# A change to a kernel

A Trainium2 kernel in raw Bass. Each change is traced through the code before it is run; then its result is given, and at the end why.

## The inputs

The reference program's inputs, by name, type and shape:

~~~text
x: float32 [12500, 64]
src: int32 [400000]
dst: int32 [400000]
edge_attr_64: float32 [400000, 64]
L0_gnn_W_lin: float32 [64, 64]
L0_gnn_b_lin: float32 [64]
L0_gnn_W1_agg: float32 [64, 16]
L0_gnn_W1_root: float32 [64, 16]
L0_gnn_b1: float32 [16]
L0_gnn_W2_agg: float32 [16, 64]
L0_gnn_W2_root: float32 [16, 64]
L0_gnn_b2: float32 [64]
L1_gnn_Wn: float32 [64, 64]
L1_gnn_bn: float32 [64]
L1_gnn_We1: float32 [64, 64]
L1_gnn_be1: float32 [64]
L1_gnn_We2: float32 [64, 64]
L1_gnn_be2: float32 [64]
L1_gnn_Wc: float32 [64, 64]
L1_gnn_bc: float32 [64]
L1_gnn_Wp: float32 [64, 64]
L1_gnn_bp: float32 [64]
~~~

## The kernel

This version passes the check below. Parts that the changes do not touch are left out, as marked.

~~~python
import concourse.bass as bass
import concourse.mybir as mybir
from contextlib import ExitStack
F32 = mybir.dt.float32
F32R = mybir.dt.float32r
I32 = mybir.dt.int32
BF16 = mybir.dt.bfloat16
F16 = mybir.dt.float16
ALU = mybir.AluOpType
ACT = mybir.ActivationFunctionType
AX = mybir.AxisListType
P = 128
V = 12500
E = 400000
F = 64
H = 16
LOG2 = 0.6931471805599453
EPS = 1e-5
SLOTS = 25
EB = P * SLOTS
NB = E // EB
PAIRS = (SLOTS + 1) // 2
HALVES = ((0, 13), (13, SLOTS))
GROUPS = ((0, 4), (4, 7), (7, 10), (10, 13))
NG = len(GROUPS)
WIN = 128
NW = -(-V // WIN)
VP = NW * WIN
ACC = V - 1 + WIN
NQ = NW
VN = P * NQ
NPAIR = NQ // 2
XCUT = (0, 8, 24, 40, NPAIR)
ACUT = (0, 24, NPAIR)
BCUT = (0, 30, 60, 90, NQ)
CQ = 7
PCUT = (0, 14, 42, 70, NQ)
NPACK = NQ // CQ
GQ = 8
NGQ = -(-NQ // GQ)
HALF = VN // 2
DQ = 7
ND = NQ // DQ
DN = DQ * F
assert NB * EB == E and VN <= ACC and NPACK * CQ == NQ
ROW0 = 4 * H
HI, MID, ONES, LO = 0, H, 2 * H, 3 * H
SIZE = (3, 3, 3, 2)
SEL = sum(SIZE)
NGR = len(SIZE)
AT = (0, 3, 6, 9)
BANK0 = (0, 3, 0, 3)
HI2 = 4
HI1 = 25
PR = 125
# ... lines 56 to 61 stand in the diff
HALF_BANK = (0, 1, 6)
GLOW = 7
GHIGH = NQ // GLOW
GHALF = GHIGH // 2
assert GLOW * GHIGH == NQ and GHALF * F <= 512
def gnn_kernel(nc, x, xw, src, src_sel, src_gate, dst_all, edge_t, W_linT, b_lin, W1_agg, W1_root, b1, W2_parts, W2_diag, WnT, bn, We1T, be1,
               We2T, be2, WcT, bc, WpT, bp, out):
    ctx = ExitStack()
    with ctx:
        def sb(name, shape, dt=F32):
            return ctx.enter_context(nc.sbuf_tensor(name, shape, dt))
        def pb(name, shape):
            return ctx.enter_context(nc.psum_tensor(name, shape, F32))
        def sem(name):
            return ctx.enter_context(nc.semaphore(name))
# ... lines 77 to 85 left out
        def nodes(t):
            return t.rearrange("(p q) c -> p q c", q=NQ)
# ... lines 88 to 90 left out
        ident = sb("ident", [P, P])
        iota_i = sb("iota_i", [P, P], I32)
        iota_row = sb("iota_row", [P, WIN])
        iota_half = sb("iota_half", [P, WIN], BF16)
        win_base_i = sb("win_base_i", [P, NW + 1], I32)
        win_base = sb("win_base", [P, NW + 1])
        upto = sb("upto", [P, P])
        add_parts = sb("add_parts", [P, H + 1])
        ones_row = sb("ones_row", [1, P])
        ones_blk = sb("ones_blk", [F, P])
        ones_all = sb("ones_all", [NB, P])
        w_linT = sb("w_linT", [F, F])
        w1_both = sb("w1_both", [F, 2 * H])
        c_lin = sb("c_lin", [F, 1])
        r_b1 = sb("r_b1", [1, H])
# ... lines 106 to 112 stand in the diff
        bn_all = sb("bn_all", [P, F])
        bp_all = sb("bp_all", [P, F])
        wc = sb("wc", [P, F])
        wp_2 = sb("wp_2", [P, F])
        we2 = sb("we2", [F, F])
        we1_2 = sb("we1_2", [P, P])
        we2_2 = sb("we2_2", [P, P])
        c_be1 = sb("c_be1", [P, 1])
        n_be1 = sb("n_be1", [P, 1])
        c_bc = sb("c_bc", [P, 1])
        n_bc = sb("n_bc", [P, 1])
        bc_off = sb("bc_off", [P, 1])
        be1_off = sb("be1_off", [F, 1])
        be1_wide = sb("be1_wide", [F, P])
        bc_wide = sb("bc_wide", [F, P])
        r_be2 = sb("r_be2", [1, F])
        be2_wide = sb("be2_wide", [P, 8 * F])
        dst_f = sb("dst_f", [P, NB, SLOTS])
        ext_t = sb("ext_t", [NB, 2, 2])
        ext_i = sb("ext_i", [NB, 2], I32)
        win_lo = sb("win_lo", [NB, 2])
        win_hi = sb("win_hi", [NB, 2])
        win_n = sb("win_n", [NB, 2])
# ... lines 136 to 138 left out
        big = sb("big", [P, 2, SLOTS * F])
# ... lines 140 to 146 left out
        gate_hi = sb("gate_hi", [P, NB, GSEL])
# ... lines 148 to 153 left out
        spare = sb("spare", [P, NPACK * P])
# ... lines 155 to 158 left out
        picked = mid.enter_context(nc.sbuf_tensor("picked", [P, SEL, H], F32))
        root = mid.enter_context(nc.sbuf_tensor("root", [P, NQ, H], F32))
        h1_deg = mid.enter_context(nc.sbuf_tensor("h1_deg", [P, NQ, H + 1], F32))
        deg = mid.enter_context(nc.sbuf_tensor("deg", [P, NQ], F32))
        split_sb = mid.enter_context(nc.sbuf_tensor("split_sb", [P, 2, HI1 * HI2, H], F32R))
        banks = pb("banks", [P, 8 * 512])
        bank = [banks[:, i * 512:(i + 1) * 512] for i in range(8)]
        waited = sem("waited")
        weights_in = sem("weights_in")
        first_in = sem("first_in")
        dst_in = sem("dst_in")
        iotas = sem("iotas")
        consts = sem("consts")
        small = sem("small")
        sel_src_in = sem("sel_src_in")
        sel_rows = sem("sel_rows")
        gate_src_in = sem("gate_src_in")
        most_made = sem("most_made")
        most_psum = sem("most_psum")
        gate_keys = sem("gate_keys")
        sel_out = sem("sel_out")
# ... lines 180 to 189 stand in the diff
        a_p1 = sem("a_p1")
        a_store = sem("a_store")
        loads = [(w_linT[:, :], W_linT), (w1_both[:, 0:H], W1_agg), (w1_both[:, H:2 * H], W1_root), (c_lin[:, :], b_lin),
                 (r_b1[:, :], b1), (we2[:, :], We2T), (r_be2[:, :], be2),
                 (c_be1[0:F, :], be1), (c_be1[F:P, :], be1), (c_bc[0:F, :], bc), (c_bc[F:P, :], bc),
                 (w2_parts[:, :], W2_parts), (w2_diag[:, :], W2_diag), (wc[0:F, :], WcT), (wc[F:P, :], WcT),
                 (wp_2[0:F, :], WpT), (wp_2[F:P, :], WpT),
                 (bn_all[:, :], bn.to_broadcast([P, F])), (bp_all[:, :], bp.to_broadcast([P, F]))]
        corners = [(we1_2[0:F, 0:F], We1T), (we1_2[F:P, F:P], We1T),
                   (we2_2[0:F, 0:F], We2T), (we2_2[F:P, F:P], We2T),
                   (wn_2[0:F, 0:F], WnT), (wn_2[F:P, F:P], WnT)]
        FIRST = 5
        ALL_IN = 16 * (len(loads) - FIRST + len(corners))
        def table_tiles(tiles, tag, most):
            tab = tiles.enter_context(nc.sbuf_tensor(f"{tag}_tab", [P, NQ, ROW0], BF16))
            low = tiles.enter_context(nc.sbuf_tensor(f"{tag}_low", [P, most, H], F32))
            return tab, low
        def table_rows(dve, v, rows, low_n, made):
            def part(at):
                return rows[..., at:at + H]
            dve.drain()
            dve.tensor_copy(part(HI), v)
            dve.drain()
            dve.tensor_tensor(low_n, v, part(HI), ALU.subtract)
            dve.drain()
            dve.tensor_copy(part(MID), low_n)
            dve.drain()
            dve.tensor_tensor(part(LO), low_n, part(MID), ALU.subtract).then_inc(made, 1)
        SB = SEL * P
        sel_src_i = big[0:NB, 0, 0:SB].bitcast(I32)
        sel_x_i = big[0:NB, 1, 0:SB].bitcast(I32)
        sel_p_i, sel_low_i = [hot[d][:, :, :].rearrange("p j w -> p (j w)")[0:NB, 0:SB].bitcast(I32) for d in range(2)]
        assert SB <= SLOTS * F and SB <= (HALVES[1][1] - HALVES[1][0]) * WIN
        tiles = ExitStack()
        base_diag = tiles.enter_context(nc.sbuf_tensor("base_diag", [NB, 2, NB], F32))
        win_row = tiles.enter_context(nc.sbuf_tensor("win_row", [1, 2, NB], F32))
# ... lines 226 to 235 stand in the diff
        most_1 = tiles.enter_context(nc.sbuf_tensor("most_1", [1, 1], F32))
# ... lines 237 to 244 stand in the diff
        a_out = banks[:, 0:NQ * 2 * H].rearrange("p (i w c) -> p w i c", w=2, c=2 * H)
        def halves(t):
            return t.rearrange("p (w i) c -> p w i c", w=2)
# ... lines 248 to 262 stand in the diff
                for tile, dram in corners:
                    sp.dma_start(tile, dram).then_inc(weights_in, 16)
                sp.wait_ge(sel_rows, 1)
                sp.dma_start(sel_dram, sel_row[:, :, :].rearrange("n k c -> n (k c)")).then_inc(sel_out, 16)
                for c in range(2):
                    cuts = [(w * NPAIR + ACUT[c], w * NPAIR + ACUT[c + 1]) for w in range(2)]
                    sp.wait_ge(a_p1, c + 1)
                    for a, b in cuts:
                        sp.dma_start(p1_full_v[:, a:b, :], p1_n[:, a:b, :]).then_inc(a_store, 16)
# ... lines 272 to 274 left out
                sp.wait_ge(gate_keys, 1)
                sp.dma_start(gate_dram, gate_row[:, :]).then_inc(sel_out, 16)
# ... lines 277 to 279 left out
            def _(pool):
                pool.memset(ident[:, :], 0.0)
                pool.memset(upto[:, :], 1.0)
# ... lines 283 to 292 left out
                pool.iota(win_base_i[:, :], pattern=[[WIN, NW + 1]], base=0, channel_multiplier=0).then_inc(iotas, 1)
                pool.wait_ge(iotas, 1)
                pool.affine_select(out=ident[:, :], in_=ident[:, :], compare_op=ALU.not_equal, fill=1.0,
                                   base=0, pattern=[[-1, P]], channel_multiplier=1)
                pool.affine_select(out=upto[:, :], in_=upto[:, :], compare_op=ALU.is_ge, fill=0.0,
# ... lines 298 to 302 left out
                pool.iota(digit_i[:, 0].rearrange("p h (b c) -> p h b c", c=4), pattern=[[-1, HI2], [0, 8], [1, 4]],
                          base=0, channel_multiplier=0)
                pool.iota(digit_i[:, 1].rearrange("p h (b c d) -> p h b c d", c=4, d=4),
                          pattern=[[-1, HI2], [0, 2], [1, 4], [0, 4]], base=0, channel_multiplier=0)
                pool.iota(digit_i[:, 2].rearrange("p h (b c) -> p h b c", c=16), pattern=[[-1, HI2], [1, 2], [0, 16]],
                          base=0, channel_multiplier=0)
                for part in (HI, MID, LO, ROW0 + HI, ROW0 + MID, ROW0 + LO):
                    pool.affine_select(out=add_parts[:, 0:H], in_=add_parts[:, 0:H], compare_op=ALU.not_equal,
                                       fill=1.0, base=-part, pattern=[[-1, H]], channel_multiplier=1)
                    pool.drain()
                for ones in (ONES, ROW0 + ONES):
                    pool.affine_select(out=add_parts[:, H:H + 1], in_=add_parts[:, H:H + 1], compare_op=ALU.not_equal,
# ... lines 315 to 320 stand in the diff
                    act.dma_start(tile, dram).then_inc(first_in, 16)
                act.wait_ge(iotas, 1)
                act.copy(acc[:, :], zero_col[:, :].to_broadcast([P, ACC]))
# ... lines 324 to 331 stand in the diff
                for w in range(2):
                    pe.matmul(bank[7][w * F:(w + 1) * F, 0:2 * H], w_linT[:, :], w1_both[:, :], start=True, stop=True)
# ... lines 334 to 372 stand in the diff
                dve.tensor_copy(iota_row[:, :], iota_i[:, :])
# ... lines 374 to 398 stand in the diff
                    dve.drain()
# ... lines 400 to 452 stand in the diff
                    dve.scalar_tensor_tensor(away[:, :, :], digit_i[:, k], ident[:, PR + k:PR + k + 1], away[:, :, :],
# ... lines 454 to 469 stand in the diff
                dve.tensor_scalar(bc_off[:, :], c_bc[:, :], -LOG2, None, ALU.add)
# ... lines 471 to 511 stand in the diff
            if not with_first:
                return since, to, None
            first = eng.value_load(visits[0:1, bass.ds(n + (4 + h) * NB, 1)], min_val=0, max_val=V - 1)
            return since, to, first
        def pick_phase(tag, table, full, buf, hots, tiles):
            bufs = len(buf)
            took = SLOTS - SEL
            low_hot = [tiles.enter_context(nc.sbuf_tensor(f"{tag}_low_hot{gr}", [P, HI2, SIZE[gr] * P], F32R))
                       for gr in range(NGR)]
            key_off = tiles.enter_context(nc.sbuf_tensor(f"{tag}_key_off", [P, HI2, max(SIZE) * P], F16))
            key_in = [tiles.enter_context(nc.sbuf_tensor(f"{tag}_key_in{u}", [P, SEL * P], F16)) for u in range(2)]
# ... lines 523 to 544 left out
            with nc.Block() as block:
# ... lines 546 to 616 left out
                def _(pe):
# ... lines 618 to 620 left out
                    def pick(gr, n):
                        pe.wait_ge(low_made, NGR * n + gr + 1)
                        pe.wait_ge(pick_taken, NGR * n + gr + 1)
                        for k in range(SIZE[gr]):
                            e = slice(k * P, (k + 1) * P)
                            o = bank[BANK0[gr] + k][:, 0:PICK]
                            for h in range(HI2):
                                for part in range(2):
                                    last = pe.matmul(o, low_hot[gr][:, h, e],
                                                     split_sb[:, part, h * HI1:(h + 1) * HI1, :],
                                                     start=(h == 0 and part == 0), stop=(h == HI2 - 1 and part == 1))
                        last.then_inc(pick_psum, 1)
                    def add_up(h, n, g, u):
                        a, b = HALVES[h]
                        since, to, _ = windows(pe, n, h, False)
# ... lines 636 to 640 left out
                        with pe.Fori(since, to) as visit:
                            pe.wait_ge(acc_added[h], visit + 1)
                            pe.wait_ge(hot_made[h], visit + 1)
                            for j in range(a, b):
                                c = (j % 2) * ROW0
                                last = pe.matmul(sums[h][c:c + ROW0, :], buf[u][:, j, :], hots[h][:, j - a, :],
                                                 start=(j < a + 2), stop=(j >= b - 2))
                            last.then_inc(hot_used[h], 1)
# ... lines 649 to 667 left out
                def _(dve):
                    def split_table():
# ... lines 670 to 672 left out
                        for h in range(2):
# ... lines 674 to 679 left out
                            dve.tensor_tensor(rests[:, at], full_in[h], top, ALU.subtract).then_inc(split_made, 1)
# ... lines 681 to 686 left out
                    def parts(u):
# ... lines 688 to 695 left out
                        dve.tensor_tensor(o[:, :, LO:LO + H], rest[:, :, :], o[:, :, MID:MID + H],
                                          ALU.subtract).then_inc(msgs_made, 1)
# ... lines 698 to 709 left out
                    def half(h, n, since, to, first):
                        with dve.Fori(since, to) as visit:
# ... lines 712 to 719 left out
                            a_w = acc[:, bass.ds(start, WIN)]
                            dve.tensor_tensor(a_w, a_w, sums[h], ALU.add).then_inc(acc_added[h], 1)
                    def body(n, g, u):
                        since, to, first = windows(dve, n, 0, True)
# ... lines 724 to 728 left out
                        since, to, first = windows(dve, n, 1, True)
# ... lines 730 to 748 left out
        def gate_phase(tag, table, buf, hots, tiles):
# ... lines 750 to 764 left out
            low_hot = [tiles.enter_context(nc.sbuf_tensor(f"{tag}_low_hot{s}", [P, GLOW, P], F32R)) for s in range(GSEL)]
# ... lines 766 to 795 left out
            with nc.Block() as block:
                @block.sync
                def _(sp):
# ... lines 799 to 804 left out
                    def keys_ahead(n, u):
                        sp.wait_ge(low_made, GSEL * n + GSEL)
# ... lines 807 to 839 left out
                def _(pe):
# ... lines 841 to 850 left out
                    def second_layer(n):
                        for q, (a, b) in enumerate(GROUPS):
                            pe.wait_ge(s1_made, NG * n + q + 1)
                            for k in range(a, b):
                                last = pe.matmul(pZ[q][:, (k - a) * P:(k - a + 1) * P], s1[:, k * P:(k + 1) * P],
                                                 we2_2[:, :], start=True, stop=True)
                            last.then_inc(z2_psum, 1)
                    def pick(n, s):
                        pe.wait_ge(low_made, GSEL * n + s + 1)
                        for c in range(2):
                            half = 2 * s + c
                            o = bank[HALF_BANK[half % 3]][:, 0:GHALF * F]
                            pe.wait_ge(pick_taken, 2 * GSEL * n + half + 1)
                            for h in range(GLOW):
                                for part in range(2):
                                    last = pe.matmul(o, low_hot[s][:, h, :],
                                                     hn_split[:, part, h * GHIGH + c * GHALF:h * GHIGH + (c + 1) * GHALF, :],
                                                     start=(h == 0 and part == 0), stop=(h == GLOW - 1 and part == 1))
                            last.then_inc(pick_psum, 1)
                    def add_up(h, n, u):
                        a, b = HALVES[h]
                        since, to, _ = windows(pe, n, h, False)
# ... lines 873 to 875 left out
                        with pe.Fori(since, to) as visit:
                            pe.wait_ge(acc_added[h], visit + 1)
                            pe.wait_ge(hot_made[h], visit + 1)
                            for j in range(a, b):
                                c = (j % 2) * F
                                last = pe.matmul(sums[h][c:c + F, :], buf[u][:, j, 0:F], hots[h][:, j - a, :],
                                                 start=(j < a + 2), stop=(j >= b - 2))
                            last.then_inc(hot_used[h], 1)
# ... lines 884 to 911 left out
                def _(act):
                    act.preload_act_table_set("natural_log_exp_and_others")
                    def log_of(o, in_, bias, made):
# ... lines 915 to 921 left out
                        act.activation(o, o, ACT.Ln, bias=1.0).then_inc(made, 1)
# ... lines 923 to 934 left out
                    def low_hots(n, s, turn, u):
# ... lines 936 to 939 left out
                        if not isinstance(n, int) or n > 0:
                            act.wait_ge(pick_psum, 2 * GSEL * n + 2 * (s + 1 - GSEL))
# ... lines 942 to 966 left out
                def _(dve):
# ... lines 968 to 973 left out
                    def first_activation(n):
                        for q in range(NG):
                            cs, w = cols_of(q)
                            dve.wait_ge(log1_made, NG * n + q + 1)
                            dve.scalar_tensor_tensor(s1[:, cs], pZ[q][:, 0:w], n_be1[:, :], lg1[:, cs],
                                                     ALU.max, ALU.add).then_inc(s1_made, 1)
                    def second_values(n):
                        for q in range(NG):
                            cs, w = cols_of(q)
                            dve.wait_ge(z2_psum, NG * n + q + 1)
                            dve.tensor_tensor(u_e[:, cs], pZ[q][:, 0:w], be2_wide[:, 0:w],
                                              ALU.add).then_inc(u_made, 1)
# ... lines 986 to 991 left out
                    def take(n, s, u):
# ... lines 993 to 999 left out
                        for c in range(2):
# ... lines 1001 to 1003 left out
                            dve.wait_ge(pick_psum, 2 * GSEL * n + half + 1)
                            dve.tensor_tensor(masked[:, :, c * GHALF:(c + 1) * GHALF], found, mine,
                                              ALU.mult).then_inc(pick_taken, 1)
                        dve.drain()
                        dve.tensor_reduce(buf[u][:, took + s, :], masked[:, :, :], AX.X, ALU.add)
                    def make_hot(h, n, window, used):
# ... lines 1010 to 1012 left out
                        dve.scalar_tensor_tensor(
# ... lines 1014 to 1016 left out
                            ALU.subtract, ALU.is_equal).then_inc(hot_made[h], 1)
                    def half(h, n, since, to, first):
                        with dve.Fori(since, to) as visit:
# ... lines 1020 to 1027 left out
                            a_w = acc[:, bass.ds(start, WIN)]
                            dve.tensor_tensor(a_w, a_w, sums[h], ALU.add).then_inc(acc_added[h], 1)
                    def gate_messages(n, g, u):
# ... lines 1031 to 1034 left out
                        dve.scalar_tensor_tensor(h, gate_e[:, 0:SLOTS * F], -LOG2, h, ALU.add,
                                                 ALU.mult).then_inc(gated, 1)
# ... lines 1037 to 1079 left out
        tiles = ExitStack()
        tab, low = table_tiles(tiles, "b", BCUT[1])
# ... lines 1082 to 1088 left out
        with nc.Block() as block:
            @block.tensor
            def _(pe):
                for c in range(NBC):
# ... lines 1093 to 1095 left out
                    last.then_inc(b_psum, 1)
# ... lines 1097 to 1100 left out
                last.then_inc(b_hdT_psum, 1)
            @block.vector
            def _(dve):
                def pre(c):
# ... lines 1105 to 1114 left out
                    dve.tensor_tensor(root[:, a:b, :], mean[:, 0:b - a, :], root[:, a:b, :], ALU.add).then_inc(b_pre, 1)
# ... lines 1116 to 1134 left out
            def _(pool):
                pool.memset(tab[:, :, ONES:LO], 1.0).then_inc(b_ones, 1)
                for c in range(NBC):
# ... lines 1138 to 1140 left out
                    pool.tensor_tensor(h1_deg[:, a:b, 0:H], root[:, a:b, :],
                                       deg[:, a:b].unsqueeze(2).to_broadcast([P, b - a, H]), ALU.mult).then_inc(b_hd, 1)
            @block.sync
            def _(sp):
                sp.wait_ge(b_ones, 1)
                for c in range(NBC):
                    a, b = BCUT[c], BCUT[c + 1]
                    sp.wait_ge(b_h, c + 1)
                    sp.dma_start(h1_full_v[:, a:b, :], root[:, a:b, :]).then_inc(b_store, 16)
# ... lines 1150 to 1176 left out
        tiles = ExitStack()
        def norm_tiles(tag):
            def one(name, shape):
                return tiles.enter_context(nc.sbuf_tensor(f"{tag}_{name}", shape, F32))
# ... lines 1181 to 1186 left out
        x1T = [tiles.enter_context(nc.sbuf_tensor(f"x1T{b}", [P, GQ * F], F32)) for b in range(2)]
# ... lines 1188 to 1196 left out
        def center(dve, k, made):
# ... lines 1198 to 1202 left out
            dve.tensor_tensor(y, y, per_node(st_mean, 0, CQ), ALU.subtract).then_inc(made, 1)
        with nc.Block() as block:
            @block.tensor
            def _(pe):
                for k in range(NPACK):
# ... lines 1208 to 1214 left out
                    last.then_inc(c_psum, 1)
                def turn(g):
# ... lines 1217 to 1223 left out
                    last.then_inc(f_xT_psum, 1)
# ... lines 1225 to 1354 left out
        tiles = ctx.enter_context(ExitStack())
# ... lines 1356 to 1527 left out
~~~

## The check

Each version is built for the chip and then run in the instruction-level simulator with its race detector on. The run must end, and the outputs must be finite and agree with the reference within bounds. A version can fail by a data race, a semaphore race, a deadlock, NaN or inf, wrong values, a read of memory that it has not written, or a refusal by the build. The simulator fills memory that was never written with NaN and refuses most reads of bytes that still belong to an earlier tile.

## Change 1, to the kernel above

~~~diff
--- before.py
+++ after.py
@@ -56,6 +56,7 @@
 DIGITS = 3
 PICK = HI1 * H
 TOP12 = -4096
+WHOLE = 1.5 * 2.0 ** 23
 BIG = 2.0 ** 126
 assert PR * HI1 * HI2 == V and PR + DIGITS == P and HI1 <= HI2 ** DIGITS and PICK <= 512
 GSEL = 3
@@ -106,7 +107,7 @@
         w1_pair = sb("w1_pair", [P, 4 * H])
         zero_col = sb("zero_col", [P, 1])
         bias_1 = sb("bias_1", [1, 2 * H])
-        bias_wide = sb("bias_wide", [1, 16, 2 * H])
+        bias_all = sb("bias_all", [P, 2 * H])
         w2_parts = sb("w2_parts", [2 * ROW0, F])
         w2_diag = sb("w2_diag", [CQ * (H + 1), CQ * F])
         wn_2 = sb("wn_2", [P, P])
@@ -180,10 +181,14 @@
         ext_psum = sem("ext_psum")
         ext_sb = sem("ext_sb")
         visit_psum = sem("visit_psum")
+        be2_made = sem("be2_made")
         be2_psum = sem("be2_psum")
         a_x_in = [sem(f"a_x_in{k}") for k in range(4)]
         a_w_psum = sem("a_w_psum")
         a_w = sem("a_w")
+        a_bias_psum = sem("a_bias_psum")
+        a_bias = sem("a_bias")
+        a_raw = sem("a_raw")
         a_psum = sem("a_psum")
         a_tab = sem("a_tab")
         a_root = sem("a_root")
@@ -226,10 +231,13 @@
         dst_ext = tiles.enter_context(nc.sbuf_tensor("dst_ext", [P, 4, NB], F32))
         sel_row = tiles.enter_context(nc.sbuf_tensor("sel_row", [NB, 1 + DIGITS, SB], F16))
         gate_row = tiles.enter_context(nc.sbuf_tensor("gate_row", [NB, GSEL * P], F16))
-        gate_src_i, gate_p_i = [
-            h1_deg[:, :, :].rearrange("p n c -> p (n c)")[:, k * 2 * GSEL * P:(k + 1) * 2 * GSEL * P]
-            .bitcast(I32).rearrange("p (s c) -> p s c", s=2) for k in range(2)]
-        gate_q_i = big[:, 1, 0:2 * GSEL * P].bitcast(I32).rearrange("p (s c) -> p s c", s=2)
+        gate_src_i = h1_deg[:, :, :].rearrange("p n c -> p (n c)")[:, 0:2 * GSEL * P].bitcast(I32).rearrange(
+            "p (s c) -> p s c", s=2)
+        gate_f = h1_deg[:, :, :].rearrange("p n c -> p (n c)")[:, 2 * GSEL * P:4 * GSEL * P].rearrange(
+            "p (s c) -> p s c", s=2)
+        gate_p, gate_q = [spare[:, k * 2 * GSEL * P:(k + 1) * 2 * GSEL * P].rearrange("p (s c) -> p s c", s=2)
+                          for k in range(2)]
+        gate_h = tiles.enter_context(nc.sbuf_tensor("gate_h", [P, 2, GSEL * P], F32))
         digit_i = tiles.enter_context(nc.sbuf_tensor("digit_i", [P, DIGITS, HI2, 32], I32))
         ends = tiles.enter_context(nc.sbuf_tensor("ends", [P, 4], F32))
         most = tiles.enter_context(nc.sbuf_tensor("most", [P, 1], F32))
@@ -237,8 +245,6 @@
         below = tiles.enter_context(nc.sbuf_tensor("below", [P, 1], F32))
         away = tiles.enter_context(nc.sbuf_tensor("away", [P, HI2, 32], F32))
         tab, low = table_tiles(tiles, "a", 2 * (NPAIR - ACUT[1]))
-        gate_h_i = low[:, :, :].rearrange("p n f -> p (n f)")[:, 0:2 * GSEL * P].bitcast(I32).rearrange(
-            "p (s c) -> p s c", s=2)
         p1_n = tiles.enter_context(nc.sbuf_tensor("p1_n", [P, NQ, H], F32))
         x_pair = tiles.enter_context(nc.sbuf_tensor("x_pair", [P, NPAIR * P], F32))
         x_w = x_pair[:, :]
@@ -248,15 +254,14 @@
         with nc.Block() as block:
             @block.sync
             def _(sp):
+                sp.dma_start(sel_src_i, src_sel).then_inc(sel_src_in, 16)
                 for k in range(4):
                     sp.dma_start(x_w[:, XCUT[k] * P:XCUT[k + 1] * P], xw[:, XCUT[k] * P:XCUT[k + 1] * P]
                                  ).then_inc(a_x_in[k], 16)
                     if k == 1:
-                        sp.dma_start(sel_src_i, src_sel).then_inc(sel_src_in, 16)
-                        sp.dma_start(gate_src_i[:, :, :], src_gate).then_inc(gate_src_in, 16)
-                    if k == 2:
                         sp.dma_start(dst_f[:, :, :].rearrange("p n j -> p (n j)").bitcast(I32), dst_all
                                      ).then_inc(dst_in, 16)
+                sp.dma_start(gate_src_i[:, :, :], src_gate).then_inc(gate_src_in, 16)
                 for tile, dram in loads[FIRST:]:
                     sp.dma_start(tile, dram).then_inc(weights_in, 16)
                 sp.wait_ge(iotas, 1)
@@ -315,6 +320,36 @@
                                        fill=1.0, base=-ones, pattern=[[0, 1]], channel_multiplier=1)
                     pool.drain()
                 pool.sem_inc(consts, 1)
+                pool.wait_ge(a_bias, 1)
+                for c in range(2):
+                    a, b = ACUT[c], ACUT[c + 1]
+                    for k, (t, done) in enumerate(((p1_n, a_p1), (root, a_root))):
+                        v = halves(t[:, :, :])[:, :, a:b, :]
+                        pool.wait_ge(a_raw, 2 * c + k + 1)
+                        pool.tensor_tensor(v, v, bias_all[:, k * H:(k + 1) * H].unsqueeze(1).unsqueeze(1).to_broadcast(
+                            [P, 2, b - a, H]), ALU.add).then_inc(done, 1)
+                pool.wait_ge(gate_src_in, 16)
+                pool.tensor_copy(gate_f[:, :, :], gate_src_i[:, :, :])
+                pool.drain()
+                def whole_part(to, v, d):
+                    pool.tensor_scalar(to, v, 1.0 / d, -0.5 * (d - 1) / d, ALU.mult, ALU.add)
+                    for by in (WHOLE, -WHOLE):
+                        pool.drain()
+                        pool.tensor_scalar(to, to, by, None, ALU.add)
+                    pool.drain()
+                whole_part(gate_p[:, :, :], gate_f[:, :, :], NQ)
+                pool.tensor_scalar(gate_q[:, :, :], gate_p[:, :, :], -float(NQ), None, ALU.mult)
+                pool.drain()
+                pool.tensor_tensor(gate_q[:, :, :], gate_q[:, :, :], gate_f[:, :, :], ALU.add)
+                pool.drain()
+                whole_part(gate_h[:, :, :], gate_q[:, :, :], GHIGH)
+                pool.tensor_scalar(gate_f[:, 1, :], gate_h[:, 1, :], float(P), None, ALU.mult)
+                pool.tensor_scalar(gate_h[:, 0, :], gate_h[:, 0, :], -float(GHIGH), None, ALU.mult)
+                pool.drain()
+                pool.tensor_tensor(gate_row[:, :], gate_f[0:NB, 1, :], gate_p[0:NB, 1, :], ALU.add).then_inc(gate_keys, 1)
+                pool.tensor_tensor(gate_hi[:, :, :].rearrange("p n j -> p j n"),
+                                   gate_h[:, 0, 0:GSEL * NB].rearrange("p (j n) -> p j n", n=NB),
+                                   gate_q[:, 0, 0:GSEL * NB].rearrange("p (j n) -> p j n", n=NB), ALU.add)
             @block.scalar
             def _(act):
                 for tile, dram in loads[0:FIRST]:
@@ -324,8 +359,8 @@
                 for c in range(2):
                     a, b = ACUT[c], ACUT[c + 1]
                     act.wait_ge(a_psum, (3, 7)[c])
-                    act.copy(halves(p1_n[:, :, :])[:, :, a:b, :], a_out[:, :, a:b, 0:H]).then_inc(a_p1, 1)
-                    act.copy(halves(root[:, :, :])[:, :, a:b, :], a_out[:, :, a:b, H:2 * H]).then_inc(a_root, 1)
+                    act.copy(halves(p1_n[:, :, :])[:, :, a:b, :], a_out[:, :, a:b, 0:H]).then_inc(a_raw, 1)
+                    act.copy(halves(root[:, :, :])[:, :, a:b, :], a_out[:, :, a:b, H:2 * H]).then_inc(a_raw, 1)
             @block.tensor
             def _(pe):
                 pe.wait_ge(first_in, 16 * FIRST)
@@ -334,39 +369,42 @@
                 pe.matmul(bank[7][0:1, 2 * H:4 * H], c_lin[:, :], w1_both[:, :], start=True,
                           stop=True).then_inc(a_w_psum, 1)
                 pe.wait_ge(a_w, 1)
+                pe.matmul(bank[7][:, 4 * H:6 * H], ones_row[:, :], bias_1[:, :], start=True, stop=True).then_inc(a_bias_psum, 1)
                 for b in range(7):
                     n = min(8, NPAIR - 8 * b)
                     if 8 * b in XCUT:
                         pe.wait_ge(a_x_in[XCUT.index(8 * b)], 16)
-                    pe.matmul(bank[b][:, 0:n * 4 * H], ones_row[:, :], bias_wide[:, 0:2 * n, :], start=True, stop=False)
                     for i in range(n):
                         k = 8 * b + i
                         last = pe.matmul(bank[b][:, i * 4 * H:(i + 1) * 4 * H], x_w[:, k * P:(k + 1) * P],
-                                         w1_pair[:, :], start=False, stop=(i == n - 1))
+                                         w1_pair[:, :], start=True, stop=True)
                     last.then_inc(a_psum, 1)
                 pe.wait_ge(consts, 1)
-                pe.wait_ge(weights_in, ALL_IN)
-                pe.wait_ge(a_root, 2)
+                pe.wait_ge(a_raw, 2)
+                pe.wait_ge(small, 1)
+                for k in range(4):
+                    last = pe.transpose(bank[0][0:NB, k * P:(k + 1) * P], dst_ext[:, k, :], ident[:, :])
+                last.then_inc(ext_psum, 1)
+                pe.wait_ge(ext_sb, 1)
+                for h in range(2):
+                    row = bank[1 + h][0:1, :]
+                    pe.matmul(row[:, 0:NB], win_n[:, h:h + 1], upto[0:NB, 0:NB], start=True, stop=True)
+                    pe.matmul(row[:, NB:2 * NB], win_n[:, h:h + 1], ident[0:NB, 0:NB], start=True, stop=True)
+                    pe.matmul(row[:, 2 * NB:3 * NB], win_lo[:, h:h + 1], ident[0:NB, 0:NB], start=True, stop=True)
+                pe.wait_ge(a_bias, 1)
+                pe.matmul(bank[7][:, 0:2 * NB], ones_all[:, :], base_diag[:, :, :], start=True,
+                          stop=True).then_inc(visit_psum, 1)
+                pe.wait_ge(a_raw, 4)
                 pe.wait_ge(most_made, 1)
                 pe.transpose(bank[6][0:1, P:2 * P], most[:, :], ident[:, :]).then_inc(most_psum, 1)
                 pe.wait_ge(most_made, 2)
                 pe.matmul(bank[6][:, 2 * P:2 * P + 1], ones_row[:, :], most_1[:, :], start=True,
                           stop=True).then_inc(most_psum, 1)
-                pe.wait_ge(small, 1)
-                for k in range(4):
-                    last = pe.transpose(bank[5][0:NB, k * P:(k + 1) * P], dst_ext[:, k, :], ident[:, :])
-                last.then_inc(ext_psum, 1)
-                pe.wait_ge(ext_sb, 1)
-                for h in range(2):
-                    row = bank[4 + h][0:1, :]
-                    pe.matmul(row[:, 0:NB], win_n[:, h:h + 1], upto[0:NB, 0:NB], start=True, stop=True)
-                    pe.matmul(row[:, NB:2 * NB], win_n[:, h:h + 1], ident[0:NB, 0:NB], start=True, stop=True)
-                    pe.matmul(row[:, 2 * NB:3 * NB], win_lo[:, h:h + 1], ident[0:NB, 0:NB], start=True, stop=True)
-                pe.matmul(bank[7][:, 0:2 * NB], ones_all[:, :], base_diag[:, :, :], start=True,
-                          stop=True).then_inc(visit_psum, 1)
-                pe.matmul(bank[6][:, 0:F], be1_wide[:, :], we2[:, :], start=True, stop=False)
-                pe.matmul(bank[6][:, 0:F], ones_row[:, :], r_be2[:, :], start=False, stop=True)
-                pe.matmul(bank[6][:, F:2 * F], bc_wide[:, :], wp_2[0:F, :], start=True, stop=True).then_inc(be2_psum, 1)
+                pe.wait_ge(weights_in, ALL_IN)
+                pe.wait_ge(be2_made, 1)
+                pe.matmul(bank[5][:, 0:F], be1_wide[:, :], we2[:, :], start=True, stop=False)
+                pe.matmul(bank[5][:, 0:F], ones_row[:, :], r_be2[:, :], start=False, stop=True)
+                pe.matmul(bank[5][:, F:2 * F], bc_wide[:, :], wp_2[0:F, :], start=True, stop=True).then_inc(be2_psum, 1)
             @block.vector
             def _(dve):
                 dve.wait_ge(iotas, 1)
@@ -374,25 +412,23 @@
                 dve.tensor_copy(iota_half[:, :], iota_i[:, :])
                 dve.tensor_copy(win_base[:, :], win_base_i[:, :])
                 dve.tensor_copy(node_off[:, :], node_off_i[:, :])
+                dve.wait_ge(sel_src_in, 16)
+                dve.tensor_single_scalar(sel_x_i, sel_src_i, HI2.bit_length() - 1, ALU.arith_shift_right)
+                dve.tensor_scalar(sel_low_i, sel_src_i, HI2 - 1, 7, ALU.bitwise_and, ALU.logical_shift_left)
+                dve.drain()
+                dve.tensor_single_scalar(sel_p_i, sel_x_i, 1311, ALU.mult)
+                dve.drain()
+                dve.tensor_single_scalar(sel_p_i, sel_p_i, 15, ALU.arith_shift_right)
+                dve.drain()
+                dve.scalar_tensor_tensor(sel_x_i, sel_p_i, -float(HI1), sel_x_i, ALU.mult, ALU.add)
+                dve.tensor_tensor(sel_row[:, 0, :], sel_low_i, sel_p_i, ALU.add)
                 dve.wait_ge(iotas, 2)
                 dve.wait_ge(a_w_psum, 1)
                 for w in range(2):
                     dve.tensor_copy(w1_pair[w * F:(w + 1) * F, w * 2 * H:(w + 1) * 2 * H],
                                     bank[7][w * F:(w + 1) * F, 0:2 * H])
                 dve.tensor_copy(bias_1[:, 0:H], bank[7][0:1, 2 * H:3 * H])
-                dve.tensor_tensor(bias_1[:, H:2 * H], bank[7][0:1, 3 * H:4 * H], r_b1[:, :], ALU.add)
-                dve.drain()
-                dve.tensor_copy(bias_wide[:, :, :], bias_1[:, :].unsqueeze(1).to_broadcast([1, 16, 2 * H])).then_inc(a_w, 1)
-                dve.wait_ge(sel_src_in, 16)
-                dve.tensor_single_scalar(sel_x_i, sel_src_i, HI2.bit_length() - 1, ALU.arith_shift_right)
-                dve.tensor_scalar(sel_low_i, sel_src_i, HI2 - 1, 7, ALU.bitwise_and, ALU.logical_shift_left)
-                dve.drain()
-                dve.tensor_single_scalar(sel_p_i, sel_x_i, 1311, ALU.mult)
-                dve.drain()
-                dve.tensor_single_scalar(sel_p_i, sel_p_i, 15, ALU.arith_shift_right)
-                dve.drain()
-                dve.tensor_tensor(sel_row[:, 0, :], sel_low_i, sel_p_i, ALU.add)
-                dve.scalar_tensor_tensor(sel_x_i, sel_p_i, -float(HI1), sel_x_i, ALU.mult, ALU.add)
+                dve.tensor_tensor(bias_1[:, H:2 * H], bank[7][0:1, 3 * H:4 * H], r_b1[:, :], ALU.add).then_inc(a_w, 1)
                 dve.drain()
                 for k in range(DIGITS):
                     dve.tensor_scalar(sel_low_i, sel_x_i, 7 - 2 * k, 3 << 7, ALU.logical_shift_left, ALU.bitwise_and)
@@ -400,53 +436,24 @@
                     last = dve.tensor_scalar(sel_row[:, 1 + k, :], sel_low_i, float(PR + k), None, ALU.add)
                     dve.drain()
                 last.then_inc(sel_rows, 1)
-                for c in range(2):
-                    if c == 1:
-                        dve.wait_ge(dst_in, 16)
-                        dve.tensor_copy(dst_f[:, :, :], dst_f[:, :, :].bitcast(I32))
-                        dve.drain()
-                        for h, (j, k) in enumerate(HALVES):
-                            dve.tensor_reduce(dst_ext[:, h, :], dst_f[:, :, j:k], AX.X, ALU.min)
-                            last = dve.tensor_reduce(dst_ext[:, 2 + h, :], dst_f[:, :, j:k], AX.X, ALU.max)
-                        last.then_inc(small, 1)
+                dve.wait_ge(dst_in, 16)
+                dve.tensor_copy(dst_f[:, :, :], dst_f[:, :, :].bitcast(I32))
+                dve.wait_ge(a_bias_psum, 1)
+                dve.tensor_copy(bias_all[:, :], bank[7][:, 4 * H:6 * H]).then_inc(a_bias, 1)
+                dve.drain()
+                for h, (j, k) in enumerate(HALVES):
+                    dve.tensor_reduce(dst_ext[:, h, :], dst_f[:, :, j:k], AX.X, ALU.min)
+                    last = dve.tensor_reduce(dst_ext[:, 2 + h, :], dst_f[:, :, j:k], AX.X, ALU.max)
+                last.then_inc(small, 1)
+                def rows_of(c):
                     a, b = ACUT[c], ACUT[c + 1]
                     dve.wait_ge(a_p1, c + 1)
                     dve.tensor_reduce(ends[:, c:c + 1], halves(p1_n[:, :, :])[:, :, a:b, :], AX.XYZ, ALU.max)
                     dve.tensor_reduce(ends[:, 2 + c:3 + c], halves(p1_n[:, :, :])[:, :, a:b, :], AX.XYZ, ALU.min)
                     table_rows(dve, halves(p1_n[:, :, :])[:, :, a:b, :], halves(tab[:, :, :])[:, :, a:b, :],
                                low[:, 0:2 * (b - a), :].rearrange("p (w i) h -> p w i h", w=2), a_tab)
-                dve.wait_ge(gate_src_in, 16)
-                dve.drain()
-                dve.tensor_single_scalar(gate_p_i[:, :, :], gate_src_i[:, :, :], 1, ALU.arith_shift_right)
-                dve.drain()
-                dve.tensor_single_scalar(gate_p_i[:, :, :], gate_p_i[:, :, :], 2675, ALU.mult)
-                dve.drain()
-                dve.tensor_single_scalar(gate_p_i[:, :, :], gate_p_i[:, :, :], 17, ALU.arith_shift_right)
-                dve.drain()
-                dve.scalar_tensor_tensor(gate_q_i[:, :, :], gate_p_i[:, :, :], -float(NQ), gate_src_i[:, :, :],
-                                         ALU.mult, ALU.add)
-                dve.drain()
-                dve.tensor_single_scalar(gate_h_i[:, :, :], gate_q_i[:, :, :], 2341, ALU.mult)
-                dve.drain()
-                dve.tensor_single_scalar(gate_h_i[:, :, :], gate_h_i[:, :, :], 15, ALU.arith_shift_right)
-                dve.drain()
-                dve.scalar_tensor_tensor(gate_row[:, :], gate_h_i[0:NB, 1, :], float(P), gate_p_i[0:NB, 1, :],
-                                         ALU.mult, ALU.add).then_inc(gate_keys, 1)
-                dve.scalar_tensor_tensor(gate_hi[:, :, :].rearrange("p n j -> p j n"),
-                                         gate_h_i[:, 0, 0:GSEL * NB].rearrange("p (j n) -> p j n", n=NB), -float(GHIGH),
-                                         gate_q_i[:, 0, 0:GSEL * NB].rearrange("p (j n) -> p j n", n=NB),
-                                         ALU.mult, ALU.add)
+                rows_of(0)
                 dve.wait_ge(consts, 1)
-                dve.drain()
-                dve.tensor_scalar(ends[:, 2:4], ends[:, 2:4], -1.0, None, ALU.mult)
-                dve.drain()
-                dve.tensor_reduce(most[:, :], ends[:, :], AX.X, ALU.max).then_inc(most_made, 1)
-                dve.wait_ge(most_psum, 1)
-                dve.tensor_reduce(most_1[:, :], bank[6][0:1, P:2 * P], AX.X, ALU.max)
-                dve.drain()
-                dve.tensor_scalar(most_1[:, :], most_1[:, :], 4.0, 4.0, ALU.mult, ALU.max)
-                dve.drain()
-                dve.tensor_single_scalar(most_1[:, :], most_1[:, :], BIG, ALU.min).then_inc(most_made, 1)
                 dve.tensor_scalar(away[:, :, :], digit_i[:, 0], ident[:, PR:PR + 1], None, ALU.mult)
                 for k in range(1, DIGITS):
                     dve.drain()
@@ -454,16 +461,38 @@
                                              ALU.mult, ALU.add)
                 dve.drain()
                 dve.tensor_scalar(away[:, :, :], away[:, :, :], 0.0, None, ALU.is_equal)
-                dve.drain()
-                dve.wait_ge(most_psum, 2)
-                dve.tensor_copy(below[:, :], bank[6][:, 2 * P:2 * P + 1])
-                dve.drain()
-                dve.tensor_scalar(away[:, :, :], away[:, :, :], 1.0, below[:, :], ALU.subtract, ALU.mult)
-                dve.drain()
-                for part in range(2):
-                    dve.tensor_scalar(split_sb[:, part].rearrange("p (h a) f -> p h a f", h=HI2),
-                                      away[:, :, 0:HI1].unsqueeze(3).to_broadcast([P, HI2, HI1, H]),
-                                      1.0 - part, None, ALU.mult)
+                dve.wait_ge(ext_psum, 1)
+                ext_rows = bank[0][0:NB, :].rearrange("p (k h c) -> p k h c", k=2, c=P)
+                dve.tensor_reduce(ext_t[:, 0, :], ext_rows[:, 0], AX.X, ALU.min)
+                dve.tensor_reduce(ext_t[:, 1, :], ext_rows[:, 1], AX.X, ALU.max)
+                dve.drain()
+                dve.tensor_copy(win_lo[:, :], ext_t[:, 0, :])
+                dve.tensor_tensor(win_hi[:, :], ext_t[:, 1, :], ext_t[:, 0, :], ALU.subtract)
+                dve.drain()
+                dve.tensor_copy(ext_i[:, :], win_hi[:, :])
+                for h in range(2):
+                    dve.tensor_scalar(base_diag[:, h, :], ident[0:NB, 0:NB], win_lo[:, h:h + 1], None, ALU.mult)
+                dve.drain()
+                dve.tensor_single_scalar(ext_i[:, :], ext_i[:, :], WIN.bit_length() - 1, ALU.arith_shift_right)
+                dve.drain()
+                dve.tensor_copy(win_n[:, :], ext_i[:, :])
+                dve.drain()
+                dve.tensor_scalar(win_n[:, :], win_n[:, :], 1.0, None, ALU.add).then_inc(ext_sb, 1)
+                rows_of(1)
+                dve.drain()
+                dve.tensor_scalar(ends[:, 2:4], ends[:, 2:4], -1.0, None, ALU.mult)
+                dve.drain()
+                dve.tensor_reduce(most[:, :], ends[:, :], AX.X, ALU.max).then_inc(most_made, 1)
+                dve.wait_ge(visit_psum, 1)
+                for h, (j, k) in enumerate(HALVES):
+                    dve.tensor_tensor(dst_f[:, :, j:k], dst_f[:, :, j:k], bank[7][:, h * NB:(h + 1) * NB]
+                                      .unsqueeze(2).to_broadcast([P, NB, k - j]), ALU.subtract)
+                dve.wait_ge(most_psum, 1)
+                dve.tensor_reduce(most_1[:, :], bank[6][0:1, P:2 * P], AX.X, ALU.max)
+                dve.drain()
+                dve.tensor_scalar(most_1[:, :], most_1[:, :], 4.0, 4.0, ALU.mult, ALU.max)
+                dve.drain()
+                dve.tensor_single_scalar(most_1[:, :], most_1[:, :], BIG, ALU.min).then_inc(most_made, 1)
                 dve.wait_ge(weights_in, ALL_IN)
                 dve.tensor_scalar(n_be1[:, :], c_be1[:, :], -1.0, None, ALU.mult)
                 dve.tensor_scalar(n_bc[:, :], c_bc[:, :], -1.0, None, ALU.mult)
@@ -471,41 +500,29 @@
                 dve.tensor_scalar(be1_off[:, :], c_be1[0:F, :], -LOG2, None, ALU.add)
                 dve.drain()
                 dve.tensor_scalar(be1_wide[:, :], ones_blk[:, :], be1_off[:, :], None, ALU.mult)
-                dve.tensor_scalar(bc_wide[:, :], ones_blk[:, :], bc_off[0:F, :], None, ALU.mult)
-                dve.wait_ge(ext_psum, 1)
-                ext_rows = bank[5][0:NB, :].rearrange("p (k h c) -> p k h c", k=2, c=P)
-                dve.tensor_reduce(ext_t[:, 0, :], ext_rows[:, 0], AX.X, ALU.min)
-                dve.tensor_reduce(ext_t[:, 1, :], ext_rows[:, 1], AX.X, ALU.max)
-                dve.drain()
-                dve.tensor_copy(win_lo[:, :], ext_t[:, 0, :])
-                dve.tensor_tensor(win_hi[:, :], ext_t[:, 1, :], ext_t[:, 0, :], ALU.subtract)
-                dve.drain()
-                dve.tensor_copy(ext_i[:, :], win_hi[:, :])
-                for h in range(2):
-                    dve.tensor_scalar(base_diag[:, h, :], ident[0:NB, 0:NB], win_lo[:, h:h + 1], None, ALU.mult)
-                dve.drain()
-                dve.tensor_single_scalar(ext_i[:, :], ext_i[:, :], WIN.bit_length() - 1, ALU.arith_shift_right)
-                dve.drain()
-                dve.tensor_copy(win_n[:, :], ext_i[:, :])
-                dve.drain()
-                dve.tensor_scalar(win_n[:, :], win_n[:, :], 1.0, None, ALU.add).then_inc(ext_sb, 1)
-                dve.wait_ge(visit_psum, 1)
-                for h, (j, k) in enumerate(HALVES):
-                    dve.tensor_tensor(dst_f[:, :, j:k], dst_f[:, :, j:k], bank[7][:, h * NB:(h + 1) * NB]
-                                      .unsqueeze(2).to_broadcast([P, NB, k - j]), ALU.subtract)
+                dve.tensor_scalar(bc_wide[:, :], ones_blk[:, :], bc_off[0:F, :], None, ALU.mult).then_inc(be2_made, 1)
                 made = visits[:, :].rearrange("o (k h n) -> o k h n", k=3, h=2)
                 for h in range(2):
-                    row = bank[4 + h][0:1, :]
+                    row = bank[1 + h][0:1, :]
                     dve.tensor_copy(win_row[:, h, :], row[:, NB:2 * NB])
                     dve.tensor_copy(made[:, 1, h, :], row[:, 0:NB])
                     dve.tensor_copy(made[:, 2, h, :], row[:, 2 * NB:3 * NB])
                 dve.drain()
                 for h in range(2):
-                    dve.tensor_tensor(made[:, 0, h, :], bank[4 + h][0:1, 0:NB], win_row[:, h, :], ALU.subtract)
+                    dve.tensor_tensor(made[:, 0, h, :], bank[1 + h][0:1, 0:NB], win_row[:, h, :], ALU.subtract)
+                dve.wait_ge(most_psum, 2)
+                dve.tensor_copy(below[:, :], bank[6][:, 2 * P:2 * P + 1])
+                dve.drain()
+                dve.tensor_scalar(away[:, :, :], away[:, :, :], 1.0, below[:, :], ALU.subtract, ALU.mult)
+                dve.drain()
+                for part in range(2):
+                    dve.tensor_scalar(split_sb[:, part].rearrange("p (h a) f -> p h a f", h=HI2),
+                                      away[:, :, 0:HI1].unsqueeze(3).to_broadcast([P, HI2, HI1, H]),
+                                      1.0 - part, None, ALU.mult)
                 dve.wait_ge(be2_psum, 1)
-                for k in range(8):
-                    dve.tensor_copy(be2_wide[:, k * F:(k + 1) * F], bank[6][:, 0:F])
-                dve.tensor_tensor(bp_all[:, :], bp_all[:, :], bank[6][:, F:2 * F], ALU.add)
+                dve.tensor_copy(be2_wide[:, :].rearrange("p (k f) -> p k f", f=F),
+                                bank[5][:, 0:F].unsqueeze(1).to_broadcast([P, 8, F]))
+                dve.tensor_tensor(bp_all[:, :], bp_all[:, :], bank[5][:, F:2 * F], ALU.add)
         def windows(eng, n, h, with_first):
             since = eng.value_load(visits[0:1, bass.ds(n + h * NB, 1)], min_val=0, max_val=NB * NW - 1)
             to = eng.value_load(visits[0:1, bass.ds(n + (2 + h) * NB, 1)], min_val=1, max_val=NB * NW)
~~~

### Trace

1. Hunks in order.
 - `WHOLE = 1.5 * 2**23` is added. `bias_wide` gives way to `bias_all [P, 32]`.
 - New semaphores: `be2_made`, `a_bias_psum`, `a_bias`, `a_raw`.
 - The gate scratch is re-homed: `gate_f` in `h1_deg`, `gate_p`/`gate_q` in `spare`, and a new tile `gate_h`.
 - SP: the `src_sel` load moves first, `dst_all` follows piece 1, and `src_gate` follows all of x.
 - Pool adds the bias and does the gate arithmetic in float.
 - ACT copies increment `a_raw`.
 - PE: a bias matmul goes into bank 7 columns 64:96. The extent work moves to banks 0 to 2 and be2 to bank 5.
 - DVE: selection work comes earlier, `rows_of` runs in two separate places, and the tail is reordered.

2. Shapes. `h1_deg` has 98*17 = 1666 columns. `gate_src_i` takes 0:768 and `gate_f` 768:1536. `spare` has 14*128 = 1792 columns, and `gate_p`/`gate_q` take 0:1536. All fit. `gate_h` adds 3072 bytes per partition and `bias_all` 128, against 2048 reserved for `bias_wide`: a net 1152 bytes. The SBUF total cannot be formed. Hidden uses of `spare` in this block cannot be judged.

3. Are `w1_pair` and `bias_1` complete when PE reads them? The drain before the increment is gone, and `.then_inc(a_w, 1)` sits on the last of four DVE operations. All four are on one engine, whose queue the Trainium skill states to be strict FIFO for VectorE. FIFO issue alone does not state completion, but the same page ties an engine instruction's semaphore to its own completion, and the skill says each DVE operation starts after the pipe drains. A held next operation (the partition start changes from 0 to 64 and back) waits for all earlier ones too. No later DVE operation here reads these bytes. The four reduces under one `small` increment have the same form. The remaining doubt is small.

4. Bank 7. PE writes weights and bias rows, DVE reads them, and `pe.wait_ge(a_w, 1)` precedes the bias matmul. DVE reads 64:96 after `a_bias_psum` 1. PE's next write there, the visit matmul over columns 0:250, follows `pe.wait_ge(a_bias, 1)`. DVE's later read waits on `visit_psum`. Each handover has a wait.

5. Banks 0 to 6. `a_out` gives index i the columns 64i:64i+64. Chunk 0 is i 0:24, columns 0:1536, banks 0 to 2, matching `a_psum` 3. Chunk 1 is columns 1536:3136, banks 3 to 6, matching 7. Could PE reuse a bank under an ACT read? The transposes into bank 0 and the rows in banks 1 and 2 follow `pe.wait_ge(a_raw, 2)`, both chunk-0 copies. Banks 6 and 5 are reused after `a_raw` 4. Meanwhile ACT is only in banks 3 to 6. DVE reads bank 0 after `ext_psum`, and banks 1 and 2 after `visit_psum`, which follows the row matmuls on PE. PE never returns to those three.

6. Bank 6 afterwards: PE transposes to 128:256; DVE reduces it after `most_psum` 1. PE waits for `most_made` 2, incremented after that reduce, before writing column 256. DVE reads that column after `most_psum` 2 while PE is only in bank 5. The bank 5 result is read after `be2_psum`. Its third matmul has `start=True` and clears bits, but the accumulated columns 0:64 are already closed.

7. Dropping accumulation: each x matmul is `start=True, stop=True` over its own 64 columns. A later clear touches bits and not data, so the earlier columns stay. The values lack only the bias. Pool adds `bias_all[:, 0:16]` to `p1_n` and `16:32` to `root`, matching the column split in `bias_1`.

8. Pool's bias operands are SBUF only, as GpSimd needs. The view is [P, 2, 24 or 25, 16], three free dimensions, the depth `table_rows` uses on the strided `tab`; the bias broadcasts with zero steps. ACT increments `a_raw` to 1, 2, 3, 4 in the order p1, root, p1, root; Pool waits for 2c+k+1, the same order. `a_p1` now comes from Pool, after the addition, so SP's store and DVE's `rows_of` see biased rows. Chunk 1 is written while DVE reads chunk 0: distinct bytes.

9. Gate arithmetic, v = 98k + r, r from 0 to 97. v/98 - 0.49490 lies within k ± 0.4949. Adding 12582912 leaves a float32 spacing of 1, so it rounds to k, and subtracting is exact. Each step is its own instruction with a drain between. For 14 the margin is k ± 0.464. At v = 12499: k = 127, r = 53; then 53/14 - 0.464 = 3.32, giving 3. The row key is 3*128 + 127 = 511; the maximum 895 is exact in F16. `gate_hi` is q - 14h, as before.

10. Drains there: does `gate_row` read `gate_f[:, 1]` fresh? A drain stands after the two scalings. The overwritten `gate_f` was last read by the `gate_q` addition, which a drain followed. Every Pool operation stays on its own partitions, so no core reads another's output. `gate_keys` is on the `gate_row` addition, which SP waits for. `gate_src_in` is now waited for by Pool, the only reader.

11. Earlier selection block: `sel_x_i` and `sel_low_i` are written after `sel_src_in` 16. The in-place `scalar_tensor_tensor` follows drains, and a drain precedes the digit loop. The move loses the `iotas` 2 and `a_w_psum` waits before writes to `hot` and `big`. Whether Pool's left-out lines touch those buffers before `iotas` 2 is not shown, so that cannot be decided.

12. Deadlock trace.
 - DVE needs `sel_src_in`, `a_w_psum`, `dst_in` and `a_bias_psum`. SP's loads have no DVE predecessor, and PE supplies the others after `a_w`.
 - DVE sets `a_bias` and `small`; Pool then delivers `a_p1` 1 once `a_raw` 1 is in, and `consts` precedes that on Pool.
 - PE gets `small`, sets `ext_psum`; DVE after `rows_of(0)` sets `ext_sb`; PE sets `visit_psum`.
 - `rows_of(1)` needs only `a_raw` 3 through Pool, then `most_made` 1, `most_psum` 1, `most_made` 2, `most_psum` 2.
 - `be2_made` is set before DVE waits for `be2_psum`. No cycle appears.

13. DVE tail hazards. `ends` has a drain before negation. `low` is reused by `rows_of(1)` after many drains. `away` after `is_equal` loses its adjacent drain, but the extent section's drains precede its next read, and `below` has its own. `be1_wide` and `bc_wide` follow the drain after `bc_off`. `base_diag` needs `ident`, covered by `consts`, and is drained before `ext_sb`. `win_row` is drained before the subtraction.

14. The broadcast `be2_wide` copy reads `bank[5][:, 0:F]` with a zero step into SBUF: one PSUM input, legal. The `bp_all` addition also has a single PSUM input.

15. Weighing: no fault follows from the printed lines. The riskiest new accesses are PE's early reuse of banks 0 to 2, closed by `pe.wait_ge(a_raw, 2)`, and the moved selection writes, which rest on unseen lines. The forecast is that the version passes.

Verdict before the run: it passes the check (chance of passing: 82 in 100).

### Result

The version passed the check. It also gave the right result on a Trainium2 chip.

## Why change 1 passed

A near version failed with a data race:

~~~text
RaceCondition: Single-core race (core 0)
READ(big) without proper synchronization with prior op WRITE(big) which is DVE instruction #9, but this READ is only synchronized with DVE instructions through #8.
Prior Instruction I-308 : DVE TensorScalarPtr out=[dt.int32@big_set+1600:[[3200, 125], [1, 1408]]] in=[dt.int32@hot0_set:[[1664, 125], [1, 1408]], -25, dt.int32@big_set+1600:[[3200, 125], [1, 1408]]] op0=AluOpType.mult reverse0=False op1=AluOpType.add reverse1=False apply_transpose=False is_tensor_scalar_addr=False is_scalar_tensor_tensor=True is_tensor_tensor_scan=False negate_second_output=False 
[cut]
~~~

From that version to this one:

~~~diff
--- before.py
+++ after.py
@@ -403,7 +403,7 @@
                 pe.wait_ge(weights_in, ALL_IN)
                 pe.wait_ge(be2_made, 1)
-                pe.matmul(bank[6][:, 0:F], be1_wide[:, :], we2[:, :], start=True, stop=False)
-                pe.matmul(bank[6][:, 0:F], ones_row[:, :], r_be2[:, :], start=False, stop=True)
-                pe.matmul(bank[6][:, F:2 * F], bc_wide[:, :], wp_2[0:F, :], start=True, stop=True).then_inc(be2_psum, 1)
+                pe.matmul(bank[5][:, 0:F], be1_wide[:, :], we2[:, :], start=True, stop=False)
+                pe.matmul(bank[5][:, 0:F], ones_row[:, :], r_be2[:, :], start=False, stop=True)
+                pe.matmul(bank[5][:, F:2 * F], bc_wide[:, :], wp_2[0:F, :], start=True, stop=True).then_inc(be2_psum, 1)
             @block.vector
             def _(dve):
@@ -430,4 +430,5 @@
                 dve.tensor_copy(bias_1[:, 0:H], bank[7][0:1, 2 * H:3 * H])
                 dve.tensor_tensor(bias_1[:, H:2 * H], bank[7][0:1, 3 * H:4 * H], r_b1[:, :], ALU.add).then_inc(a_w, 1)
+                dve.drain()
                 for k in range(DIGITS):
                     dve.tensor_scalar(sel_low_i, sel_x_i, 7 - 2 * k, 3 << 7, ALU.logical_shift_left, ALU.bitwise_and)
@@ -521,6 +522,6 @@
                 dve.wait_ge(be2_psum, 1)
                 dve.tensor_copy(be2_wide[:, :].rearrange("p (k f) -> p k f", f=F),
-                                bank[6][:, 0:F].unsqueeze(1).to_broadcast([P, 8, F]))
-                dve.tensor_tensor(bp_all[:, :], bp_all[:, :], bank[6][:, F:2 * F], ALU.add)
+                                bank[5][:, 0:F].unsqueeze(1).to_broadcast([P, 8, F]))
+                dve.tensor_tensor(bp_all[:, :], bp_all[:, :], bank[5][:, F:2 * F], ALU.add)
         def windows(eng, n, h, with_first):
             since = eng.value_load(visits[0:1, bass.ds(n + h * NB, 1)], min_val=0, max_val=NB * NW - 1)
~~~

The weakest point is the selection block that moved ahead of the weight copies. `dve.scalar_tensor_tensor(sel_x_i, sel_p_i, -float(HI1), sel_x_i, ALU.mult, ALU.add)` writes `sel_x_i`, and the digit loop reads it back through `dve.tensor_scalar(sel_low_i, sel_x_i, ...)`. The `dve.drain()` just before `for k in range(DIGITS):` orders the two. The old kernel had a drain at the same place, before that loop.

The near version lacked that line. Its message names the writer by operands: `hot0_set` times -25 plus `big_set+1600` (25 * 64), 1408 (11 * 128) wide. That is the statement above. The read is ordered only through DVE #8. The reading instruction is cut; likely it is the loop's first `tensor_scalar`. The intervening waits, `iotas` 2 and `a_w_psum`, concern other engines and order no earlier DVE write.

The deciding rule comes from the message, and agrees with the Trainium skill: a same-engine VectorE read-after-write is not made safe by program order. The skill also measured that one intervening DVE operation removes the stale read, and five stand here, so chip harm from this read without the drain is doubtful and not run.

The trace in hindsight. The forecast was right. Step 11 decided it with "a drain precedes the digit loop"; step 15 named the moved selection writes among the riskiest accesses, beside the early reuse of banks 0 to 2, which closes by `pe.wait_ge(a_raw, 2)`.

Step 3 is false in "each DVE operation starts after the pipe drains": the skill says an operation that is not held starts earlier, and that this flush is no data-visibility fence. Its conclusion on `a_w` stands with the passing run and the chip result. Step 12 is false in "PE supplies the others after `a_w`": PE increments `a_w_psum` before it waits for `a_w`, and only `a_bias_psum` comes after; its finding of no cycle stands.

Steps 2 and 11 rested on left-out lines: other uses of `spare`, and Pool's use of `hot` and `big` before `iotas` 2. The pass shows no fault there in the simulator, and the chip gave the right result.

The other numbers recount: 1152 bytes, 895, banks 0 to 2 and 3 to 6.

To carry over. When a block of VectorE instructions is moved ahead of others, follow each of its in-place writes to the next VectorE read of those bytes and check that a drain or a wait that orders that write still stands between; waits on other engines that do not order it do not count.
